# A change to a kernel

A Trainium2 kernel in raw Bass. Each change is traced through the code before it is run; then its result is given, and at the end why.

## The inputs

From the reference program:

~~~python
kernel_name = 'mk_adaln_d1_jaxref_r8_8e0eb6'
~~~

The reference program's inputs, by name, type and shape:

~~~text
L0_attn_x: float32 [8, 512, 128]
L0_attn_Wq: float32 [128, 128]
L0_attn_bq: float32 [128]
L0_attn_Wk: float32 [128, 128]
L0_attn_bk: float32 [128]
L0_attn_Wv: float32 [128, 128]
L0_attn_bv: float32 [128]
L0_attn_Wo: float32 [128, 128]
L0_attn_bo: float32 [128]
L0_attn_Wpk: float32 [128, 128]
L0_attn_bpk: float32 [128]
L0_attn_Wpq: float32 [128, 128]
L0_attn_bpq: float32 [128]
L0_attn_rel_emb: float32 [128, 128]
L0_ffn_gate_w: float32 [8, 128]
L0_ffn_expert_gate: float32 [8, 352, 128]
L0_ffn_expert_up: float32 [8, 352, 128]
L0_ffn_expert_down: float32 [8, 128, 352]
L0_ffn_shared_gate: float32 [352, 128]
L0_ffn_shared_up: float32 [352, 128]
L0_ffn_shared_down: float32 [128, 352]
L0_c: float32 [8, 128]
L0_wmod: float32 [128, 768]
~~~

## The kernel

This version passes the check below. Parts that the changes do not touch are left out, as marked.

~~~python
import numpy as np
import concourse.bass as bass
from concourse import mybir
from contextlib import ExitStack
F32 = mybir.dt.float32
BF16 = mybir.dt.bfloat16
ALU = mybir.AluOpType
ACT = mybir.ActivationFunctionType
AX = mybir.AxisListType
B, T, C = 8, 512, 128
H, D = 16, 8
P = 128
NB = T // P
R = P // D
NA = P // R
SPAN = 64
E, F = 8, 352
NE = E + 1
FC = [(0, 128), (128, 128), (256, 96)]
NF = len(FC)
# ... lines 21 to 37 stand in the diff
            return ctx.enter_context(nc.sbuf_tensor(name, shape, dt))
        def sem(name):
# ... lines 40 to 49 stand in the diff
        wu_sb = sb("wu_sb", [P, NE, F])
        wd_sb = sb("wd_sb", [P, NE, NF, C])
        c_sb = sb("c_sb", [P, B])
        mod_in = sb("mod_in", [P, B])
        id_sb = sb("id_sb", [P, P])
        place_sb = sb("place_sb", [P, R])
        own_sb = sb("own_sb", [P, H])
# ... lines 57 to 79 stand in the diff
        mx = sb("mx", [P, NB, NB])
        neg_max = sb("neg_max", [P, 2, NB])
# ... lines 82 to 88 left out
        ctxT, y_sb, x_res = rstd2, xc2, h2
        probs_flat = probs[:, :, :, :, :].rearrange("p s i n k -> p (s i n k)")
        pT_flat = pT_sb[:, :, :, :].rearrange("p i n q -> p (i n q)")
        hid = probs_flat[:, 0:2 * NF * T].rearrange("p (u t) -> p u t", t=T)
# ... lines 93 to 99 stand in the diff
        S = ps[:, 0:4, :]
        PT0, XB, VB = 4, 6, 7
        loads, tabs, parts_out = sem("loads"), sem("tabs"), sem("parts_out")
        ones_rows, rows_set = sem("ones_rows"), sem("rows_set")
        consts = sem("consts")
        setup_pe, setup_dve, setup_act = sem("setup_pe"), sem("setup_dve"), sem("setup_act")
        rows_out = sem("rows_out")
        chain, chain_prep, chain_setup = sem("chain"), sem("chain_prep"), sem("chain_setup")
        x_loaded, res_loaded, stacked, stored = sem("x_loaded"), sem("res_loaded"), sem("stacked"), sem("stored")
        mean1, cent1, sq1s, var1, rstd1s, h1s = (sem(n) for n in ("mean1", "cent1", "sq1s", "var1", "rstd1s", "h1s"))
        mean2, cent2, sq2s, var2, rstd2s, h2s = (sem(n) for n in ("mean2", "cent2", "sq2s", "var2", "rstd2s", "h2s"))
# ... lines 111 to 124 stand in the diff
            body(B - 1, True)
        block = ctx.enter_context(nc.Block())
        @block.sync
        def _(sp):
            for dst, src in ((rel_sb[:, 0, :], rel), (rel_sb[:, 1, :], rel_rev), (cols_sb[:, :], cols),
                             (w_in[:, 3, :], wpk), (w_in[:, 4, :], wpq), (c_sb[:, :], c),
# ... lines 131 to 151 stand in the diff
                    if not isinstance(value, int):
                        sp.compute_val(value)
                n1, n_stacked, n_heads, n_qk, n_ends = waits
                sp.wait_ge(qk_parts, n1)
                sp.wait_ge(stacked, n_stacked)
                for i in range(3):
                    sp.dma_start(parts_dram[i], part[i][:, :, :]).then_inc(parts_out, 16)
# ... lines 159 to 185 stand in the diff
            sp.wait_ge(stored, 16 * B)
        @block.tensor
# ... lines 188 to 194 stand in the diff
            last.then_inc(setup_pe, 1)
# ... lines 196 to 212 stand in the diff
                mm(ps[:, VB, :], w_in[:, 1, :], hT[:, :]).then_inc(k_ps, 1)
            def prep_v_ends(n):
                pe.wait_ge(qk_done, n + 1)
                for t in range(NB):
                    last = mm(ps[:, XB, t * P:(t + 1) * P], hT[:, t * P:(t + 1) * P], w_in[:, 2, :])
                last.then_inc(v_ps, 1)
                mm(ps[0:2 * H, VB, :], ends[:, 0, :], qk[:, 0, :]).then_inc(eq_ps, 1)
# ... lines 220 to 283 stand in the diff
                    pe.wait_ge(t_dve, b * (2 * H) + 2 * h + i - 1)
                elif h > 0:
                    pe.wait_ge(t_act, b * (2 * H) + 2 * (h - 1) + i + 1)
                for n in range(NB):
                    last = pe.transpose(ps[:, PT0 + i % 2, n * P:(n + 1) * P], probs[:, h % 2, i, n, :], id_sb[:, :])
                last.then_inc(t_ps, 1)
            def times_v(b, h, i):
# ... lines 291 to 296 left out
                for n in range(NB):
                    o = ((h % HG) * NB + i) * (D + 1)
                    last = mm(ps[:, VB, o:o + D + 1], pT_sb[:, i, n, :], v_sb[:, (i + n) % NB, h, :], n == 0, n == NB - 1)
                if i == NB - 1 and h % HG == HG - 1:
# ... lines 301 to 318 stand in the diff
                        transpose_probs(b, h - 1, 3)
                        times_v(b, h - 1, 2)
                        times_v(b, h - 1, 3)
                pe.wait_ge(ctx_done, (b + 1) * (H // HG))
                for i in range(NB):
                    last = pe.transpose(ps[:, PT0, i * P:(i + 1) * P], ctx_sb[:, i, :], id_sb[:, :])
                last.then_inc(ct_ps, 1)
                pe.wait_ge(ct_done, b + 1)
                mm(ps[:, PT0 + 1, :], w_in[:, 5, :], ctxT[:, :]).then_inc(wo_ps, 1)
                pe.wait_ge(x1_done, b + 1)
                mm(ps[:, PT0, :], ones_c[:, :], x1[:, :]).then_inc(mean2, 1)
                pe.wait_ge(sq2s, b + 1)
                mm(ps[:, PT0 + 1, :], ones_c[:, :], rstd2[:, :]).then_inc(var2, 1)
                pe.wait_ge(h2s, b + 1)
# ... lines 333 to 339 stand in the diff
                        if u >= 2:
                            pe.wait_ge(hid_done, b * (NE * NF) + u - 1)
                        mm(ps[0:fn, u % 2, :], wg_sb[:, e, f0:f0 + fn], h2[:, :])
                        mm(ps[0:fn, 2 + u % 2, :], wu_sb[:, e, f0:f0 + fn], h2[:, :]).then_inc(gu_ps, 1)
                def down(e):
# ... lines 345 to 349 left out
                    for t in range(NB):
                        for f, (f0, fn) in enumerate(FC):
                            last = mm(ps[:, PT0 + e % 2, t * C:(t + 1) * C], hid[0:fn, (e % 2) * NF + f, t * P:(t + 1) * P],
                                      wd_sb[0:fn, e, f, :], f == 0, f == NF - 1)
                    last.then_inc(dn_ps, 1)
                up(0)
                for e in range(NE):
                    if e + 1 < NE:
                        up(e + 1)
# ... lines 359 to 364 stand in the diff
                last.then_inc(at_ps, 1)
                pe.wait_ge(y_done, b + 1)
# ... lines 367 to 383 stand in the diff
            def body(b, last_batch):
                for h in range(H + 1):
                    if h < H:
                        act.wait_ge(max_done, b * H + h + 1)
                        for i in range(NB):
                            act.activation(probs[:, h % 2, i, :, :], S[:, :, i * P:(i + 1) * P], ACT.Exp,
                                           bias=neg_max[:, h % 2, i:i + 1]).then_inc(exp_done, 1)
# ... lines 391 to 397 stand in the diff
                    for f, (f0, fn) in enumerate(FC):
                        u = e * NF + f
# ... lines 400 to 404 left out
                for e in range(NE):
                    if e + 1 < NE:
# ... lines 407 to 432 stand in the diff
                ins.then_inc(chain_setup, 1)
                dve.wait_ge(chain_setup, done[0])
            dve.wait_ge(setup_pe, 1)
            link(dve.tensor_copy(mods[:, :, :].rearrange("p b i -> p i b"),
# ... lines 437 to 439 left out
            for i in (2, 5):
                g = mods[:, :, i]
                link(dve.tensor_scalar(mod_t[:, :, 0], g, 0.0, 2.0, ALU.is_ge, ALU.mult))
                link(dve.tensor_scalar(mod_t[:, :, 0], mod_t[:, :, 0], 1.0, None, ALU.subtract))
                link(dve.scalar_tensor_tensor(mod_t[:, :, 1], g, -1.0, g, ALU.mult, ALU.max))
                link(dve.tensor_scalar(mod_t[:, :, 1], mod_t[:, :, 1], 0.25, None, ALU.max))
# ... lines 446 to 464 stand in the diff
                ins.then_inc(chain_prep, 1)
                dve.wait_ge(chain_prep, n * CHAIN_PREP + pchain[0])
# ... lines 467 to 486 stand in the diff
                dve.wait_ge(k_ps, n + 1)
                dve.tensor_scalar(qk[:, 1, :], ps[:, VB, :], cols_sb[:, 1:2], None, ALU.add).then_inc(qk_done, 1)
            def prep_v_ends(n):
                dve.wait_ge(v_ps, n + 1)
                dve.tensor_tensor(v_sb[:, :, :, 0:D].rearrange("p n h d -> p n h d"),
                                  ps[:, XB, :].rearrange("p (n h d) -> p n h d", n=NB, h=H),
                                  bv_sb[:, :].rearrange("p (h d) -> p h d", h=H).unsqueeze(1).to_broadcast([P, NB, H, D]),
                                  ALU.add).then_inc(v_done, 1)
                dve.wait_ge(eq_ps, n + 1)
                dve.tensor_copy(ends_qk[:, 0, :], ps[0:2 * H, VB, :]).then_inc(eq_done, 1)
            def prep_ends_k(n):
                dve.wait_ge(ek_ps, n + 1)
                dve.tensor_copy(ends_qk[:, 1, :], ps[0:2 * H, XB, :]).then_inc(ek_done, 1)
# ... lines 500 to 528 stand in the diff
            def body(b, last_batch):
                count = [0]
                def link(ins):
                    count[0] += 1
                    ins.then_inc(chain, 1)
# ... lines 534 to 542 stand in the diff
                def copy_probs(h, i):
                    dve.wait_ge(t_ps, b * (H * NB) + h * NB + i + 1)
                    dve.tensor_copy(pT_sb[:, i, :, :].rearrange("p n q -> p (n q)"), ps[:, PT0 + i % 2, :]).then_inc(t_dve, 1)
                def context(g):
# ... lines 547 to 549 left out
                    for j in range(HG):
                        hs = slice((g * HG + j) * D, (g * HG + j + 1) * D)
                        last = dve.tensor_tensor(ctx_sb[:, :, hs], v[:, j * NB:(j + 1) * NB, 0:D],
                                                 rsum[:, j * NB:(j + 1) * NB].unsqueeze(2).to_broadcast([P, NB, D]), ALU.mult)
                    last.then_inc(ctx_done, 1)
                for h in range(H + 1):
# ... lines 556 to 569 stand in the diff
                dve.wait_ge(wo_ps, b + 1)
                link(dve.tensor_scalar(x1[:, :], ps[:, PT0 + 1, :], cols_sb[:, 4:5], mod_cur[:, 2:3], ALU.add, ALU.mult))
                dve.wait_ge(res_loaded, b * 16 + 16)
                dve.tensor_tensor(x1[:, :], x1[:, :], x_res[:, :], ALU.add).then_inc(x1_done, 1)
                dve.wait_ge(x1_done, b + 1)
                dve.wait_ge(mean2, b + 1)
                dve.tensor_tensor(xc2[:, :], x1[:, :], ps[:, PT0, :], ALU.subtract).then_inc(cent2, 1)
                dve.wait_ge(rstd2s, b * 2 + 2)
                link(dve.tensor_tensor(xc2[:, :], xc2[:, :], rstd2[:, :], ALU.mult))
                dve.tensor_scalar(h2[:, :], xc2[:, :], mod_cur[:, 4:5], mod_cur[:, 3:4], ALU.mult, ALU.add).then_inc(h2s, 1)
# ... lines 580 to 585 left out
                dve.tensor_tensor(gl[:, :, :], g1[:, :, :], wide_(gs[:, 0, :]), ALU.subtract).then_inc(gate_in, 1)
# ... lines 587 to 605 left out
                def hidden(e):
                    for f, (f0, fn) in enumerate(FC):
# ... lines 608 to 611 left out
                        dve.tensor_tensor(hid[0:fn, (e % 2) * NF + f, :], sg[0:fn, u % 2, :], ps[0:fn, 2 + u % 2, :],
                                          ALU.mult).then_inc(hid_done, 1)
                def add_expert(e):
# ... lines 615 to 617 left out
                    for t in range(NB):
# ... lines 619 to 621 left out
                        elif e < E:
                            last = dve.scalar_tensor_tensor(acc[:, t, :], src, comb[:, t, e:e + 1], acc[:, t, :], ALU.mult, ALU.add)
                    if e == E:
                        last = dve.tensor_tensor(acc[:, :, :], acc[:, :, :], ps[:, PT0 + e % 2, :].rearrange("p (t c) -> p t c", t=NB), ALU.add)
                    last.then_inc(acc_done, 1)
                n = b + 1
                after = {}
                if not last_batch:
                    def first(n):
                        link(dve.tensor_copy(mod_next[:, :], mods[:, bass.ds(b + 1, 1), :].rearrange("p a i -> p (a i)")))
# ... lines 632 to 641 stand in the diff
                        hidden(e + 1)
                    add_expert(e)
                    if e in after:
                        after[e](n)
                dve.wait_ge(at_ps, b + 1)
                dve.scalar_tensor_tensor(y_sb[:, :], ps[:, PT0 + 1, :], mod_cur[:, 5:6], x1[:, :], ALU.mult, ALU.add).then_inc(y_done, 1)
# ... lines 648 to 650 left out
def shape_constants():
    r = np.arange(P)
    return {
# ... lines 654 to 659 stand in the diff
    import numpy as _np
    import concourse.bacc as _bacc
    from concourse.bass_utils import run_bass_kernel_spmd as _run
    a = {k: _np.asarray(v) for k, v in inputs.items()}
# ... lines 664 to 682 stand in the diff
    ins = [nc.dram_tensor("in_" + k, v.shape, F32, kind="ExternalInput").ap() for k, v in arrays.items()]
    out = nc.dram_tensor("out", [B, C, T], F32, kind="ExternalOutput").ap()
    adaln_layer(nc, *ins, out)
    r = _run(nc, [{"in_" + k: v for k, v in arrays.items()}], core_ids=[0])
    return _np.ascontiguousarray(r.results[0]["out"].transpose(0, 2, 1))
~~~

## The check

Each version is built for the chip and then run in the instruction-level simulator with its race detector on. The run must end, and the outputs must be finite and agree with the reference within bounds. A version can fail by a data race, a semaphore race, a deadlock, NaN or inf, wrong values, a read of memory that it has not written, or a refusal by the build. The simulator fills memory that was never written with NaN and refuses most reads of bytes that still belong to an earlier tile. The race detector takes semaphore waits and drains, with what follows from them, as order. Queue order serves between TensorE's matmuls and transposes, except in the row-tile case below; on another engine it does not order a compute instruction's write after an earlier compute instruction's read, whatever the distance. It also counts as data races, when nothing orders them, two engines on one PSUM bank and 32-partition quadrant, reads included; two matmuls from different row tiles of one tiling mode into one bank and quadrant; and two Pool instructions in which different Q7 cores both read or both write the same 16 partitions, the cores being counted from each operand's start partition. A wait on an engine's compute instruction covers its earlier compute instructions. Most reads of SBUF or PSUM bytes last written under another tensor's name are refused, padding included.

## Change 1, to the kernel above

~~~diff
--- before.py
+++ after.py
@@ -21,17 +21,19 @@
 SCALE = float(1.0 / np.sqrt(np.float32(D * 3)))
 EPS = 1e-5
 EW = 256
-ZW = 48
+WIN = 256
+SLOTS = 4
+QUAD = 4
+CHUNKS = NB * H // QUAD
 HG = 4
-QK0, QK1 = 64, 64 + 6 * D
-LEFT0, RIGHT0 = QK0 - 6, QK1
-ROWS = QK1 + 6
-WL = {"c_mid": 240, "c_left": 64, "c_right": 64, "p_mid": 240, "p_left": 112, "p_right": 112}
-WS = {"c_mid": 16, "c_left": 64, "c_right": 144, "p_mid": 16, "p_left": 144, "p_right": 16}
-CHAIN = 48
+CONST = 64
+ROWS = CONST + 9
+TAB_V = (-48, -112)
+TAB_W = 176
+CHAIN = 96
 CHAIN_PREP = 9
-def adaln_layer(nc, x, wq, wk, wv, wo, wpk, wpq, rel, rel_rev, cols, q_cols, bv, gate_w, w_gate, w_up,
-                w_down, c, wmod, ident, place, own_head, index, out):
+def adaln_layer(nc, x, wq, wk, wv, wo, wpk, wpq, rel, rel_rev, cols, k_cols, bv, gate_w, w_gate, w_up,
+                w_down, c, wmod, ident, place, own_head, own_quad, skew_mask, index, out):
     ctx = ExitStack()
     with ctx:
         def sb(name, shape, dt=F32):
@@ -40,10 +42,11 @@
             return ctx.enter_context(nc.semaphore(name))
         parts_dram = nc.dram_tensor("parts", [3, P, 2, T], BF16, kind="Internal").ap()
         ends_dram = nc.dram_tensor("end_parts", [3, 2 * H, 2, T], BF16, kind="Internal").ap()
-        rows_dram = nc.dram_tensor("position_rows", [P, 6, EW], F32, kind="Internal")
+        skew_dram = nc.dram_tensor("c2p_windows", [H, NB, P, WIN], F32, kind="Internal")
+        rows_dram = nc.dram_tensor("position_rows", [P, 2, EW], F32, kind="Internal")
         w_in = sb("w_in", [P, 6, P])
         cols_sb = sb("cols_sb", [P, 6])
-        qcols = sb("qcols", [P, 2, H])
+        qcols = sb("qcols", [P, H])
         bv_sb = sb("bv_sb", [P, P])
         gw_sb = sb("gw_sb", [P, E])
         wg_sb = sb("wg_sb", [P, NE, F])
@@ -57,23 +60,29 @@
         index_sb = sb("index_sb", [P, E])
         ones_c = sb("ones_c", [P, P])
         eps_sb = sb("eps_sb", [P, 1])
-        wx = sb("wx", [P, 2, H, P])
-        tab = {k: sb("tab_" + k, [P, H, w]) for k, w in WL.items()}
+        own4_sb = sb("own4_sb", [P, QUAD])
+        mask_sb = sb("mask_sb", [P, P])
+        wx = sb("wx", [P, H, P])
+        tab = [sb(f"tab{side}", [P, H, TAB_W]) for side in range(2)]
+        pk_quad = sb("pk_quad", [P, QUAD, P])
         mods = sb("mods", [P, B, 6])
         mod_t = sb("mod_t", [P, B, 2])
         mod_cur = sb("mod_cur", [P, 6])
         mod_next = sb("mod_next", [P, 6])
         ends = sb("ends", [P, 2, 2 * H])
         x_in = sb("x_in", [P, T])
-        xc1, rstd1, hT = sb("xc1", [P, T]), sb("rstd1", [P, T]), sb("hT", [P, T])
+        norm1, hT = sb("norm1", [P, 2, T]), sb("hT", [P, T])
+        xc1, rstd1 = norm1[:, 0, :], norm1[:, 1, :]
         xc2, rstd2, h2 = sb("xc2", [P, T]), sb("rstd2", [P, T]), sb("h2", [P, T])
         qk = sb("qk", [P, 2, T])
         part = [sb(f"part{i}", [P, 2, T], BF16) for i in range(3)]
         e_part = [p[0:2 * H, :, :] for p in part]
         q_rows = sb("q_rows", [ROWS, H, T], BF16)
-        k_rows = sb("k_rows", [ROWS, H, T], BF16)
+        k_rows = [sb(f"k_rows{side}", [ROWS, H, T], BF16) for side in range(2)]
+        win = sb("win", [P, SLOTS, NB, WIN])
+        raw = sb("raw", [P, 2, QUAD, P])
+        c2p = sb("c2p", [P, 2, QUAD, P])
         v_sb = sb("v_sb", [P, NB, H, D + 1])
-        q_exp = sb("q_exp", [P, NB * NA * ZW])
         k_exp = sb("k_exp", [P, T])
         probs = sb("probs", [P, 2, NB, NB, P])
         pT_sb = sb("pT_sb", [P, NB, NB, P])
@@ -93,7 +102,8 @@
         ends_qk = probs_flat[0:2 * H, 2 * NF * T:(2 * NF + 2) * T].rearrange("p (u t) -> p u t", t=T)
         sg = pT_flat[:, 0:2 * T].rearrange("p (u t) -> p u t", t=T)
         acc = pT_flat[:, 2 * T:2 * T + NB * C].rearrange("p (n c) -> p n c", n=NB)
-        ext = probs_flat[:, 0:6 * EW].rearrange("p (i w) -> p i w", i=6)
+        ext = probs_flat[:, 0:2 * EW].rearrange("p (i w) -> p i w", i=2)
+        pos = probs_flat[:, 2 * EW:2 * EW + 2 * P].rearrange("p (i s) -> p i s", i=2)
         wm_sb = probs_flat[:, 6 * EW:6 * EW + 6 * P].rearrange("p (i n) -> p i n", i=6)
         rel_sb = pT_flat[:, 0:2 * P].rearrange("p (i n) -> p i n", i=2)
         ps = ctx.enter_context(nc.psum_tensor("ps", [P, 8, T], F32))
@@ -111,14 +121,20 @@
         q_ps, k_ps, v_ps, eq_ps, ek_ps = (sem(n) for n in ("q_ps", "k_ps", "v_ps", "eq_ps", "ek_ps"))
         qk_done, v_done, eq_done, ek_done = (sem(n) for n in ("qk_done", "v_done", "eq_done", "ek_done"))
         qk_parts, e_parts = sem("qk_parts"), sem("e_parts")
-        xq_ps, xk_ps, xq_done, xk_done = (sem(n) for n in ("xq_ps", "xk_ps", "xq_done", "xk_done"))
+        xk_ps, xk_done = sem("xk_ps"), sem("xk_done")
+        raw_ps, raw_done, mask_chain, c2p_done = (sem(n) for n in ("raw_ps", "raw_done", "mask_chain", "c2p_done"))
+        c2p_out = [sem(f"c2p_out{i}") for i in range(2)]
+        win_in = [sem(f"win_in{i}") for i in range(SLOTS)]
+        win_zero, zeroed = sem("win_zero"), sem("zeroed")
         s_ps, max_done, exp_done = sem("s_ps"), sem("max_done"), sem("exp_done")
         t_ps, t_dve, t_act, pv_ps, ctx_done = (sem(n) for n in ("t_ps", "t_dve", "t_act", "pv_ps", "ctx_done"))
         ct_ps, ct_done, wo_ps, x1_done = (sem(n) for n in ("ct_ps", "ct_done", "wo_ps", "x1_done"))
         lg_ps, gate_in, gate_exp, comb_done = (sem(n) for n in ("lg_ps", "gate_in", "gate_exp", "comb_done"))
         gu_ps, silu_done, hid_done, dn_ps, acc_done = (sem(n) for n in ("gu_ps", "silu_done", "hid_done", "dn_ps", "acc_done"))
         at_ps, y_done = sem("at_ps"), sem("y_done")
-        N_STACK = 24
+        N_STACK = 30
+        def raw_chunks(e):
+            return range((e - 5) * CHUNKS // 4, (e - 4) * CHUNKS // 4)
         def batches(eng, body):
             with eng.Fori(0, B - 1) as b:
                 body(b, False)
@@ -131,21 +147,25 @@
                              (wm_sb[:, :, :].rearrange("p i n -> p (i n)"), wmod), (id_sb[:, :], ident),
                              (own_sb[:, :], own_head), (w_in[:, 0, :], wq), (w_in[:, 1, :], wk),
                              (w_in[:, 2, :], wv), (w_in[:, 5, :], wo), (place_sb[:, :], place),
-                             (qcols[:, :, :], q_cols), (bv_sb[:, :], bv.partition_broadcast(P)),
+                             (qcols[:, :], k_cols), (bv_sb[:, :], bv.partition_broadcast(P)),
+                             (own4_sb[:, :], own_quad), (mask_sb[:, :], skew_mask),
                              (gw_sb[:, :], gate_w), (index_sb[:, :], index.partition_broadcast(P)),
                              (wg_sb[:, :, :], w_gate), (wu_sb[:, :, :], w_up),
                              (wd_sb[:, :, 0, :], w_down[0:P]), (wd_sb[:, :, 1, :], w_down[P:2 * P]),
                              (wd_sb[0:F - 2 * P, :, 2, :], w_down[2 * P:F])):
                 sp.dma_start(dst, src).then_inc(loads, 16)
             sp.dma_start(x_in[:, :], x[0, :, :]).then_inc(x_loaded, 16)
+            sp.wait_ge(win_zero, 1)
+            for h in range(H):
+                sp.dma_start(skew_dram.ap()[h].rearrange("n p w -> p n w"), win[:, h % SLOTS, :, :]).then_inc(zeroed, 16)
             sp.wait_ge(setup_dve, 4)
             sp.dma_start(rows_dram.ap(), ext).then_inc(rows_out, 16)
             sp.wait_ge(rows_out, 16)
-            for i, name in enumerate(("c_mid", "c_left", "c_right", "p_mid", "p_left", "p_right")):
+            for side in range(2):
                 for h in range(H):
-                    src = bass.AP(rows_dram, h * D * 6 * EW + i * EW + WS[name],
-                                  [[6 * EW, D], [-1, R], [1, WL[name]]])
-                    sp.dma_start(tab[name][:, h, :], src).then_inc(tabs, 16)
+                    src = bass.AP(rows_dram, (h * D * 2 + side) * EW + 128 + TAB_V[side],
+                                  [[2 * EW, D], [-1, R], [1, TAB_W]])
+                    sp.dma_start(tab[side][:, h, :], src).then_inc(tabs, 16)
             def stack_rows(n):
                 waits = n + 1, n * (16 * N_STACK), n * (H * NB), n * 96 + 48, n * 96 + 96
                 for value in waits:
@@ -159,27 +179,55 @@
                 sp.wait_ge(parts_out, n_qk)
                 sp.wait_ge(s_ps, n_heads)
                 for j, (iq, ik) in enumerate(((0, 0), (0, 1), (1, 0), (1, 1), (0, 2), (2, 0))):
-                    for rows, src in ((q_rows, parts_dram[iq, :, 0, :]), (k_rows, parts_dram[ik, :, 1, :])):
-                        sp.dma_start(rows[QK0 + D * j:QK0 + D * j + D, :, :],
+                    for rows, src in ((q_rows, parts_dram[iq, :, 0, :]), (k_rows[0], parts_dram[ik, :, 1, :]),
+                                      (k_rows[1], parts_dram[ik, :, 1, :])):
+                        sp.dma_start(rows[D * j:D * j + D, :, :],
                                      src.rearrange("(h d) t -> d h t", d=D)).then_inc(stacked, 16)
                 sp.wait_ge(e_parts, n1)
                 for i in range(3):
                     sp.dma_start(ends_dram[i], e_part[i]).then_inc(parts_out, 16)
                 sp.wait_ge(parts_out, n_ends)
                 for i in range(3):
-                    for side, row in enumerate((LEFT0, RIGHT0)):
+                    for side in range(2):
                         hs = slice(side * H, side * H + H)
-                        for rows, r, col in ((q_rows, row + i, 0), (k_rows, row + 3 + i, 1)):
+                        for rows, r, col in ((q_rows, CONST + 3 * side + i, 0), (k_rows[side], CONST + 6 + i, 1)):
                             sp.dma_start(rows[r:r + 1, :, :],
                                          ends_dram[i, hs, col, :].rearrange("(o h) t -> o h t", o=1)).then_inc(stacked, 16)
+            def load_window(h):
+                sp.dma_start(win[:, h % SLOTS, :, :], skew_dram.ap()[h].rearrange("n p w -> p n w")).then_inc(win_in[h % SLOTS], 16)
+            def store_c2p(n):
+                waits = [n * (16 * CHUNKS // 2) + (16 * CHUNKS // 2) * k // QUAD for k in (1, 4)]
+                counts = [n * CHUNKS + c + 1 for c in range(CHUNKS)]
+                for value in waits + counts:
+                    if not isinstance(value, int):
+                        sp.compute_val(value)
+                for c in range(CHUNKS):
+                    g, i = divmod(c, NB)
+                    sp.wait_ge(c2p_done, counts[c])
+                    dst = bass.AP(skew_dram, (g * QUAD * NB + i) * P * WIN,
+                                  [[WIN + 1, P], [NB * P * WIN, QUAD], [1, P]])
+                    sp.dma_start(dst, c2p[:, c % 2, :, :]).then_inc(c2p_out[c % 2], 16)
+                    if g == 2 and i == 0:
+                        for k in range(2):
+                            sp.wait_ge(c2p_out[k], waits[0])
+                        for h in range(SLOTS):
+                            load_window(h)
+                for k in range(2):
+                    sp.wait_ge(c2p_out[k], waits[1])
             sp.wait_ge(rows_set, 1)
             stack_rows(0)
+            sp.wait_ge(zeroed, 16 * H)
+            store_c2p(0)
             def body(b, last):
                 sp.dma_start(x_res[:, :], x[bass.ds(b, 1), :, :].rearrange("a p n -> p (a n)")).then_inc(res_loaded, 16)
+                for h in range(SLOTS, H):
+                    sp.wait_ge(max_done, b * H + h - SLOTS + 1)
+                    load_window(h)
                 if not last:
                     sp.wait_ge(cent1, b + 1)
                     sp.dma_start(x_in[:, :], x[bass.ds(b + 1, 1), :, :].rearrange("a p n -> p (a n)")).then_inc(x_loaded, 16)
                     stack_rows(b + 1)
+                    store_c2p(b + 1)
                 sp.wait_ge(y_done, b + 1)
                 sp.dma_start(out[bass.ds(b, 1), :, :].rearrange("a p n -> p (a n)"), y_sb[:, :]).then_inc(stored, 16)
             batches(sp, body)
@@ -188,7 +236,7 @@
         def _(pe):
             def mm(o, l, r_, start=True, stop=True):
                 return pe.matmul(o, l, r_, start=start, stop=stop)
-            pe.wait_ge(loads, 16 * 23)
+            pe.wait_ge(loads, 16 * 25)
             pe.wait_ge(setup_act, 1)
             for i in range(6):
                 last = mm(ps[:, 0, i * B:(i + 1) * B], wm_sb[:, i, :], mod_in[:, :], True, True)
@@ -196,17 +244,16 @@
             mm(ps[:, 1, 0:P], w_in[:, 3, :], rel_sb[:, 0, :]).then_inc(setup_pe, 1)
             mm(ps[:, 2, 0:P], w_in[:, 4, :], rel_sb[:, 1, :]).then_inc(setup_pe, 1)
             pe.wait_ge(consts, 2)
-            def expand_q(n, hn):
-                mm(ps[:, XB, :], wx[:, 0, hn, :], hT[:, :]).then_inc(xq_ps, 1)
-            def expand_k(n, hn):
-                mm(ps[:, XB, :], wx[:, 1, hn, :], hT[:, :]).then_inc(xk_ps, 1)
+            def expand_k(hn, bank):
+                mm(ps[:, bank, :], wx[:, hn, :], hT[:, :]).then_inc(xk_ps, 1)
             def prep_mean(n):
                 pe.wait_ge(x_loaded, n * 16 + 16)
-                pe.wait_ge(xk_done, n * H)
+                if not isinstance(n, int):
+                    pe.wait_ge(xk_done, n * H)
                 mm(ps[:, XB, :], ones_c[:, :], x_in[:, :]).then_inc(mean1, 1)
             def prep_var(n):
                 pe.wait_ge(sq1s, n + 1)
-                mm(ps[:, VB, :], ones_c[:, :], rstd1[:, :]).then_inc(var1, 1)
+                mm(ps[:, VB, :], ones_c[:, :], rstd1).then_inc(var1, 1)
             def prep_qk(n):
                 pe.wait_ge(h1s, n + 1)
                 mm(ps[:, XB, :], w_in[:, 0, :], hT[:, :]).then_inc(q_ps, 1)
@@ -220,64 +267,62 @@
             def prep_ends_k(n):
                 pe.wait_ge(v_done, n + 1)
                 mm(ps[0:2 * H, XB, :], ends[:, 1, :], qk[:, 1, :]).then_inc(ek_ps, 1)
-            def prep_x0q(n):
-                pe.wait_ge(ek_done, n + 1)
-                expand_q(n, 0)
-            def prep_x0k(n):
-                pe.wait_ge(xq_done, n * H + 1)
-                expand_k(n, 0)
-            pe.wait_ge(setup_dve, 4)
-            for stage in (prep_mean, prep_var, prep_qk, prep_v_ends, prep_ends_k, prep_x0q, prep_x0k):
+            def prep_expand(n):
+                pe.wait_ge(eq_done, n + 1)
+                expand_k(0, VB)
+            def prep_raw(n, c):
+                g, i = divmod(c, NB)
+                if c == 0:
+                    pe.wait_ge(ek_done, n + 1)
+                elif c == 1:
+                    pe.wait_ge(xk_done, n * H + 1)
+                else:
+                    pe.wait_ge(raw_done, n * CHUNKS + c - 1)
+                rows = slice(QUAD * D * g, QUAD * D * (g + 1))
+                mm(ps[:, XB + c % 2, :], qk[rows, 0, i * P:(i + 1) * P],
+                   pk_quad[rows, :, :].rearrange("p h s -> p (h s)")).then_inc(raw_ps, 1)
+            pe.wait_ge(setup_dve, 4 + QUAD)
+            for stage in (prep_mean, prep_var, prep_qk, prep_v_ends, prep_ends_k, prep_expand):
                 stage(0)
-            pe.wait_ge(tabs, 16 * 6 * H)
+            for c in range(CHUNKS):
+                prep_raw(0, c)
+            pe.wait_ge(tabs, 16 * 2 * H)
             def scores(b, h):
-                pe.wait_ge(xq_done, b * H + h + 1)
                 pe.wait_ge(xk_done, b * H + h + 1)
                 if h > 0:
                     pe.wait_ge(exp_done, b * (H * NB) + h * NB)
                 kx = k_exp[:, :].rearrange("p (n k) -> p n k", n=NB)
                 for n in (2, 1, 3, 0):
-                    order = [i for i in range(NB) if i != (0 if n == 3 else 3)]
-                    def base(i, start, stop):
+                    Sn = S[:, n, :].rearrange("p (i k) -> p i k", i=NB)
+                    def base(i, start, stop, keys=(0, P), side=None):
                         j = (i + n) % NB
-                        lo, hi = (QK0, QK1) if n == 0 else (0, QK1) if j < i else (QK0, ROWS)
-                        return mm(S[:, n, i * P:(i + 1) * P], q_rows[lo:hi, h, i * P:(i + 1) * P],
-                                  k_rows[lo:hi, h, j * P:(j + 1) * P], start, stop)
+                        side = side if side is not None else int(j > i)
+                        return mm(Sn[:, i, keys[0]:keys[1]], q_rows[:, h, i * P:(i + 1) * P],
+                                  k_rows[side][:, h, j * P + keys[0]:j * P + keys[1]], start, stop)
+                    if n == 0:
+                        for i in range(NB):
+                            base(i, i == 0, False, (0, SPAN), 0)
+                            base(i, False, False, (SPAN, P), 1)
+                        for a in range(NA):
+                            side = int(a >= NA // 2)
+                            v = -R * a - TAB_V[side]
+                            last = mm(Sn[:, :, R * a:R * a + R], tab[side][:, h, v:v + P], kx[:, :, R * a:R * a + R],
+                                      False, a == NA - 1)
+                        last.then_inc(s_ps, 1)
+                        continue
+                    wrap = 0 if n == 3 else NB - 1
+                    order = [i for i in range(NB) if i != wrap]
                     for i in order:
                         base(i, i == order[0], False)
-                    if n == 0:
-                        base(NB - 1, False, False)
-                    if n == 2:
-                        base(NB - 1, False, True).then_inc(s_ps, 1)
-                        continue
-                    Sn = S[:, n, :].rearrange("p (i k) -> p i k", i=NB)
-                    for a in range(NA):
-                        ks = slice(R * a, R * a + R)
-                        if n == 0:
-                            mm(Sn[:, :, ks], tab["p_mid"][:, h, 112 - R * a:240 - R * a], kx[:, :, ks], False, False)
-                        elif n == 1 and a < NA // 2:
-                            mm(Sn[64:128, 0:3, ks], tab["p_right"][:, h, 48 - R * a:112 - R * a], kx[:, 1:4, ks], False, False)
-                        elif n == 3 and a >= NA // 2:
-                            mm(Sn[0:64, 1:4, ks], tab["p_left"][:, h, 112 - R * a:176 - R * a], kx[:, 0:3, ks], False, False)
-                    jobs = []
-                    for i in range(NB):
-                        for a0 in range(2):
-                            for g in range(4):
-                                a = 2 * g + a0
-                                if n == 0:
-                                    jobs.append((i, g, a, 0, P, "c_mid", 112 - R * a))
-                                elif n == 3 and a < NA // 2 and i > 0:
-                                    jobs.append((i, g, a, 64 + R * a, P, "c_left", 0))
-                                elif n == 1 and a > NA // 2 - 1 and i < NB - 1:
-                                    jobs.append((i, g, a, 0, R * a - 48, "c_right", 112 - R * a))
-                    for m, (i, g, a, c0, c1, name, t0) in enumerate(jobs):
-                        A = i * NA + a
-                        w0 = 2 * ZW * (A // 2) + 32 * (A % 2)
-                        last = mm(Sn[32 * g:32 * g + 32, i, c0:c1], q_exp[:, w0:w0 + 32],
-                                  tab[name][:, h, t0:t0 + c1 - c0], False, n == 0 and m >= len(jobs) - 4)
-                    if n > 0:
-                        last = base(0 if n == 3 else NB - 1, False, True)
-                    last.then_inc(s_ps, 1)
+                    if n == 1:
+                        for a in range(NA // 2):
+                            ks, v = slice(R * a, R * a + R), SPAN - R * a - P - TAB_V[1]
+                            mm(Sn[SPAN:P, 0:NB - 1, ks], tab[1][:, h, v:v + SPAN], kx[:, 1:NB, ks], False, False)
+                    if n == 3:
+                        for a in range(NA // 2, NA):
+                            ks, v = slice(R * a, R * a + R), P - R * a - TAB_V[0]
+                            mm(Sn[0:SPAN, 1:NB, ks], tab[0][:, h, v:v + SPAN], kx[:, 0:NB - 1, ks], False, False)
+                    base(wrap, False, True).then_inc(s_ps, 1)
             def transpose_probs(b, h, i):
                 pe.wait_ge(exp_done, b * (H * NB) + h * NB + i + 1)
                 if i >= 2:
@@ -301,18 +346,16 @@
                     last.then_inc(pv_ps, 1)
             def body(b, last_batch):
                 pe.wait_ge(stacked, b * (16 * N_STACK) + 16 * N_STACK)
+                pe.wait_ge(raw_done, b * CHUNKS + CHUNKS)
                 for h in range(H + 1):
                     if h < H:
                         scores(b, h)
                     if h < H - 1:
-                        expand_q(b, h + 1)
+                        expand_k(h + 1, XB)
                     if h > 0:
                         transpose_probs(b, h - 1, 0)
                         transpose_probs(b, h - 1, 1)
                         times_v(b, h - 1, 0)
-                    if h < H - 1:
-                        pe.wait_ge(xq_done, b * H + h + 2)
-                        expand_k(b, h + 1)
                     if h > 0:
                         times_v(b, h - 1, 1)
                         transpose_probs(b, h - 1, 2)
@@ -333,7 +376,7 @@
                 for t in range(NB):
                     last = mm(ps[:, PT0, t * E:(t + 1) * E], h2[:, t * P:(t + 1) * P], gw_sb[:, :])
                 last.then_inc(lg_ps, 1)
-                preps = [] if last_batch else [prep_mean, prep_var, prep_qk, prep_v_ends, prep_ends_k, prep_x0q, prep_x0k]
+                preps = [] if last_batch else [prep_mean, prep_var, prep_qk, prep_v_ends, prep_ends_k]
                 def up(e):
                     for f, (f0, fn) in enumerate(FC):
                         u = e * NF + f
@@ -359,6 +402,11 @@
                     down(e)
                     if e < len(preps):
                         preps[e](b + 1)
+                        if preps[e] is prep_ends_k:
+                            prep_expand(b + 1)
+                    elif not last_batch:
+                        for c in raw_chunks(e):
+                            prep_raw(b + 1, c)
                 pe.wait_ge(acc_done, (b + 1) * NE)
                 for t in range(NB):
                     last = pe.transpose(ps[:, PT0 + 1, t * P:(t + 1) * P], acc[:, t, :], id_sb[:, :])
@@ -367,17 +415,24 @@
             batches(pe, body)
         @block.scalar
         def _(act):
-            act.wait_ge(loads, 16 * 23)
+            act.wait_ge(loads, 16 * 25)
             act.activation(mod_in[:, :], c_sb[:, :], ACT.Silu).then_inc(setup_act, 1)
             act.wait_ge(consts, 1)
             def norm(n, cent, sq, var, done, xc, rstd, src_bank):
                 act.wait_ge(cent, n + 1)
-                act.activation(rstd[:, :], xc[:, :], ACT.Square).then_inc(sq, 1)
+                act.activation(rstd, xc, ACT.Square).then_inc(sq, 1)
                 act.wait_ge(var, n + 1)
-                act.activation(rstd[:, :], ps[:, src_bank, :], ACT.Ln, bias=eps_sb[:, 0:1]).then_inc(done, 1)
+                act.activation(rstd, ps[:, src_bank, :], ACT.Ln, bias=eps_sb[:, 0:1]).then_inc(done, 1)
                 act.wait_ge(done, n * 2 + 1)
-                act.activation(rstd[:, :], rstd[:, :], ACT.Exp, scale=-0.5).then_inc(done, 1)
+                act.activation(rstd, rstd, ACT.Exp, scale=-0.5).then_inc(done, 1)
+            def copy_raw(n, c):
+                act.wait_ge(raw_ps, n * CHUNKS + c + 1)
+                if not isinstance(n, int) or c >= 2:
+                    act.wait_ge(c2p_done, n * CHUNKS + c - 1)
+                act.activation(raw[:, c % 2, :, :].rearrange("p h s -> p (h s)"), ps[:, XB + c % 2, :], ACT.Copy).then_inc(raw_done, 1)
             norm(0, cent1, sq1s, var1, rstd1s, xc1, rstd1, VB)
+            for c in range(CHUNKS):
+                copy_raw(0, c)
             def copy_probs(b, h, i):
                 act.wait_ge(t_ps, b * (H * NB) + h * NB + i + 1)
                 act.activation(pT_sb[:, i, :, :].rearrange("p n q -> p (n q)"), ps[:, PT0 + i % 2, :], ACT.Copy).then_inc(t_act, 1)
@@ -391,7 +446,7 @@
                     if h > 0:
                         copy_probs(b, h - 1, 2)
                         copy_probs(b, h - 1, 3)
-                norm(b, cent2, sq2s, var2, rstd2s, xc2, rstd2, PT0 + 1)
+                norm(b, cent2, sq2s, var2, rstd2s, xc2[:, :], rstd2[:, :], PT0 + 1)
                 act.wait_ge(gate_in, b + 1)
                 act.activation(gp[:, :, :], gl[:, :, :], ACT.Exp).then_inc(gate_exp, 1)
                 def silu(e):
@@ -407,26 +462,43 @@
                         silu(e + 1)
                     if not last_batch and e == 1:
                         norm(b + 1, cent1, sq1s, var1, rstd1s, xc1, rstd1, VB)
+                    if not last_batch and e >= 5:
+                        for c in raw_chunks(e):
+                            copy_raw(b + 1, c)
             batches(act, body)
         @block.gpsimd
         def _(pool):
-            for rows in (q_rows, k_rows):
-                pool.memset(rows[:, :, :], 1.0).then_inc(ones_rows, 1)
-            pool.wait_ge(ones_rows, 2)
-            for rows in (q_rows, k_rows):
-                last = pool.memset(rows[0:LEFT0, :, :], 0.0)
-            last.then_inc(rows_set, 1)
+            for rows in [q_rows] + k_rows:
+                pool.memset(rows[:, :, :], 0.0).then_inc(ones_rows, 1)
+            pool.wait_ge(ones_rows, 3)
+            pool.memset(q_rows[CONST:ROWS, :, :], 1.0)
+            pool.memset(k_rows[0][CONST:CONST + 3, :, :], 1.0)
+            pool.memset(k_rows[1][CONST:CONST + 6, :, :], 1.0).then_inc(ones_rows, 1)
+            pool.wait_ge(ones_rows, 4)
+            pool.memset(k_rows[1][CONST:CONST + 3, :, :], 0.0).then_inc(rows_set, 1)
+            def make_c2p(n, c):
+                pool.wait_ge(raw_done, n * CHUNKS + c + 1)
+                if not isinstance(n, int) or c >= 2:
+                    pool.wait_ge(c2p_out[c % 2], n * (16 * CHUNKS // 2) + (c // 2) * 16)
+                pool.tensor_tensor(c2p[:, c % 2, :, :], mask_sb[:, :].unsqueeze(1).to_broadcast([P, QUAD, P]),
+                                   raw[:, c % 2, :, 0:1].to_broadcast([P, QUAD, P]), ALU.mult).then_inc(mask_chain, 1)
+                pool.wait_ge(mask_chain, n * CHUNKS + c + 1)
+                pool.tensor_tensor(c2p[:, c % 2, :, :], c2p[:, c % 2, :, :], raw[:, c % 2, :, :], ALU.add).then_inc(c2p_done, 1)
+            pool.wait_ge(loads, 16 * 25)
+            for c in range(CHUNKS):
+                make_c2p(0, c)
+            with pool.Fori(1, B) as n:
+                for c in range(CHUNKS):
+                    make_c2p(n, c)
         @block.vector
         def _(dve):
             dve.memset(ones_c[:, :], 1.0 / C)
             dve.memset(v_sb[:, :, :, :], 1.0)
-            dve.memset(q_exp[:, :], 0.0)
+            dve.memset(win[:, :, :, :], 0.0).then_inc(win_zero, 1)
             dve.memset(eps_sb[:, :], EPS).then_inc(consts, 1)
-            dve.wait_ge(loads, 16 * 23)
-            for i in range(2):
-                last = dve.tensor_copy(wx[:, i, :, :].rearrange("p h (d r) -> p (h d) r", r=R),
-                                       w_in[:, i, :].unsqueeze(2).to_broadcast([P, P, R]))
-            last.then_inc(consts, 1)
+            dve.wait_ge(loads, 16 * 25)
+            dve.tensor_copy(wx[:, :, :].rearrange("p h (d r) -> p (h d) r", r=R),
+                            w_in[:, 1, :].unsqueeze(2).to_broadcast([P, P, R])).then_inc(consts, 1)
             done = [0]
             def link(ins):
                 done[0] += 1
@@ -446,19 +518,23 @@
                 link(dve.tensor_tensor(g, mod_t[:, :, 0], mod_t[:, :, 1], ALU.mult))
             link(dve.tensor_copy(mod_next[:, :], mods[:, 0, :]))
             dve.wait_ge(setup_pe, 3)
-            for k, (lead, col) in enumerate(((64, 2), (65, 3))):
-                row = ext[:, 3 * k, :]
-                link(dve.tensor_scalar(row[:, lead:lead + P], ps[:, 1 + k, 0:P], cols_sb[:, col:col + 1], None, ALU.add))
-                first, final = row[:, lead:lead + 1], row[:, lead + P - 1:lead + P]
-                link(dve.tensor_copy(row[:, 0:lead], first.to_broadcast([P, lead])))
-                link(dve.tensor_copy(row[:, lead + P:EW], final.to_broadcast([P, EW - lead - P])))
-                left, right = (first, final) if k == 0 else (final, first)
-                link(dve.tensor_scalar(ext[:, 3 * k + 1, :], row, left, None, ALU.subtract))
-                link(dve.tensor_scalar(ext[:, 3 * k + 2, :], row, right, None, ALU.subtract))
-                for side, end in enumerate((left, right)):
-                    dve.tensor_scalar(ends[:, k, side * H:(side + 1) * H], own_sb[:, :], end,
-                                      None if k == 0 else SCALE, ALU.mult,
-                                      *(() if k == 0 else (ALU.mult,))).then_inc(setup_dve, 1)
+            for k, col in enumerate((2, 3)):
+                link(dve.tensor_scalar(pos[:, k, :], ps[:, 1 + k, 0:P], cols_sb[:, col:col + 1], None, ALU.add))
+            end = [[pos[:, 0, 0:1], pos[:, 0, P - 1:P]], [pos[:, 1, P - 1:P], pos[:, 1, 0:1]]]
+            for k, scale in enumerate((1.0, SCALE)):
+                for side in range(2):
+                    dve.tensor_scalar(ends[:, k, side * H:(side + 1) * H], own_sb[:, :], end[k][side], scale,
+                                      ALU.mult, ALU.mult)
+            lead = EW // 2 - SPAN + 1
+            for side in range(2):
+                row = ext[:, side, :]
+                link(dve.tensor_scalar(row[:, lead:lead + P], pos[:, 1, :], end[1][side], None, ALU.subtract))
+                dve.tensor_copy(row[:, 0:lead], row[:, lead:lead + 1].to_broadcast([P, lead])).then_inc(setup_dve, 1)
+                dve.tensor_copy(row[:, lead + P:EW], row[:, lead + P - 1:lead + P].to_broadcast([P, EW - lead - P])).then_inc(setup_dve, 1)
+            link(dve.tensor_copy(mod_t[:, 0, 0:1], end[0][1]))
+            link(dve.tensor_scalar(pos[:, 0, :], pos[:, 0, :], mod_t[:, 0, 0:1], None, ALU.subtract))
+            for j in range(QUAD):
+                dve.tensor_scalar(pk_quad[:, j, :], pos[:, 0, :], own4_sb[:, j:j + 1], None, ALU.mult).then_inc(setup_dve, 1)
             pchain = [0]
             def step(ins, n):
                 pchain[0] += 1
@@ -467,20 +543,20 @@
             def prep_centre(n):
                 pchain[0] = 0
                 dve.wait_ge(mean1, n + 1)
-                dve.tensor_tensor(xc1[:, :], x_in[:, :], ps[:, XB, :], ALU.subtract).then_inc(cent1, 1)
+                dve.tensor_tensor(xc1, x_in[:, :], ps[:, XB, :], ALU.subtract).then_inc(cent1, 1)
             def prep_norm(n):
                 dve.wait_ge(rstd1s, n * 2 + 2)
-                step(dve.tensor_tensor(xc1[:, :], xc1[:, :], rstd1[:, :], ALU.mult), n)
-                dve.tensor_scalar(hT[:, :], xc1[:, :], mod_next[:, 1:2], mod_next[:, 0:1], ALU.mult, ALU.add).then_inc(h1s, 1)
-            def split(parts, src, n, waits, done_sem):
+                step(dve.tensor_tensor(xc1, xc1, rstd1, ALU.mult), n)
+                dve.tensor_scalar(hT[:, :], xc1, mod_next[:, 1:2], mod_next[:, 0:1], ALU.mult, ALU.add).then_inc(h1s, 1)
+            def split(parts, src, rest, n, waits, done_sem):
                 dve.wait_ge(parts_out, waits)
                 for i in range(3):
-                    ins = dve.tensor_copy(parts[i], src)
+                    ins = dve.tensor_copy(parts[i], src if i == 0 else rest)
                     if i == 2:
                         ins.then_inc(done_sem, 1)
                         return
                     step(ins, n)
-                    step(dve.tensor_tensor(src, src, parts[i], ALU.subtract), n)
+                    step(dve.tensor_tensor(rest, src if i == 0 else rest, parts[i], ALU.subtract), n)
             def prep_qk(n):
                 dve.wait_ge(q_ps, n + 1)
                 dve.tensor_scalar(qk[:, 0, :], ps[:, XB, :], cols_sb[:, 0:1], SCALE, ALU.add, ALU.mult)
@@ -500,29 +576,23 @@
             def prep_split_qk(n):
                 dve.wait_ge(ek_ps, n + 1)
                 dve.wait_ge(qk_done, n + 1)
-                split([p[:, :, :] for p in part], qk[:, :, :], n, n * 96, qk_parts)
+                split([p[:, :, :] for p in part], qk[:, :, :], norm1[:, :, :], n, n * 96, qk_parts)
             def prep_split_ends(n):
                 dve.wait_ge(eq_done, n + 1)
                 dve.wait_ge(ek_done, n + 1)
-                split(e_part, ends_qk, n, n * 96 + 48, e_parts)
+                split(e_part, ends_qk, ends_qk, n, n * 96 + 48, e_parts)
             place_b = place_sb[:, :].unsqueeze(1).to_broadcast([P, T // R, R])
-            def expand_q(n, h):
-                dve.wait_ge(xq_ps, n * H + h + 1)
-                dve.scalar_tensor_tensor(q_exp[:, :].rearrange("p (a z) -> p a z", z=ZW)[:, :, 0:R],
-                                         ps[:, XB, :].rearrange("p (a r) -> p a r", r=R), qcols[:, 0, h:h + 1],
-                                         place_b, ALU.add, ALU.mult).then_inc(xq_done, 1)
-            def expand_k(n, h):
+            def expand_k(n, h, bank):
                 dve.wait_ge(xk_ps, n * H + h + 1)
                 dve.scalar_tensor_tensor(k_exp[:, :].rearrange("p (a r) -> p a r", r=R),
-                                         ps[:, XB, :].rearrange("p (a r) -> p a r", r=R), qcols[:, 1, h:h + 1],
+                                         ps[:, bank, :].rearrange("p (a r) -> p a r", r=R), qcols[:, h:h + 1],
                                          place_b, ALU.add, ALU.mult).then_inc(xk_done, 1)
             prep_centre(0)
             prep_norm(0)
             prep_qk(0)
             prep_v_ends(0)
             prep_ends_k(0)
-            expand_q(0, 0)
-            expand_k(0, 0)
+            expand_k(0, 0, VB)
             prep_split_qk(0)
             prep_split_ends(0)
             assert pchain[0] == 9, pchain
@@ -534,9 +604,18 @@
                     dve.wait_ge(chain, b * CHAIN + count[0])
                 link(dve.tensor_copy(mod_cur[:, :], mods[:, bass.ds(b, 1), :].rearrange("p a i -> p (a i)")))
                 def head_max(h):
+                    w = win[:, h % SLOTS, :, :]
+                    dve.wait_ge(win_in[h % SLOTS], b * (16 * H // SLOTS) + 16 * (h // SLOTS) + 16)
                     for m, n in enumerate((2, 1, 3, 0)):
                         dve.wait_ge(s_ps, b * (H * NB) + h * NB + m + 1)
-                        ins = dve.tensor_reduce(mx[:, n, :], S[:, n, :].rearrange("p (i k) -> p i k", i=NB), AX.X, ALU.max)
+                        Sn = S[:, n, :].rearrange("p (i k) -> p i k", i=NB)
+                        if n == 1:
+                            link(dve.tensor_tensor(Sn[:, 0:NB - 1, 0:SPAN], Sn[:, 0:NB - 1, 0:SPAN], w[:, 0:NB - 1, SPAN + P:WIN], ALU.add))
+                        elif n == 3:
+                            link(dve.tensor_tensor(Sn[:, 1:NB, SPAN:P], Sn[:, 1:NB, SPAN:P], w[:, 1:NB, 0:SPAN], ALU.add))
+                        elif n == 0:
+                            link(dve.tensor_tensor(Sn, Sn, w[:, :, SPAN:SPAN + P], ALU.add))
+                        ins = dve.tensor_reduce(mx[:, n, :], Sn, AX.X, ALU.max)
                     link(ins)
                     dve.tensor_reduce(neg_max[:, h % 2, :], mx[:, :, :].rearrange("p n i -> p i n"), AX.X, ALU.max,
                                       negate=True).then_inc(max_done, 1)
@@ -556,14 +635,12 @@
                     if h < H:
                         head_max(h)
                     if h < H - 1:
-                        expand_q(b, h + 1)
+                        expand_k(b, h + 1, XB)
                     if h > HG and (h - 1) % HG == 0:
                         context((h - 1) // HG - 1)
                     if h > 0:
                         copy_probs(h - 1, 0)
                         copy_probs(h - 1, 1)
-                    if h < H - 1:
-                        expand_k(b, h + 1)
                 context(H // HG - 1)
                 dve.wait_ge(ct_ps, b + 1)
                 dve.tensor_copy(ctxT[:, :], ps[:, PT0, :]).then_inc(ct_done, 1)
@@ -632,10 +709,9 @@
                         prep_centre(n)
                     def fifth(n):
                         prep_ends_k(n)
+                        expand_k(n, 0, VB)
                         prep_split_qk(n)
-                    after = {0: first, 1: prep_norm, 2: prep_qk, 3: prep_v_ends, 4: fifth,
-                             5: lambda n: expand_q(n, 0), 6: lambda n: expand_k(n, 0),
-                             7: prep_split_ends}
+                    after = {0: first, 1: prep_norm, 2: prep_qk, 3: prep_v_ends, 4: fifth, 5: prep_split_ends}
                 hidden(0)
                 for e in range(NE):
                     if e + 1 < NE:
@@ -654,6 +730,8 @@
         "ident": np.eye(P, dtype=np.float32),
         "place": ((r % R)[:, None] == np.arange(R)[None, :]).astype(np.float32) * np.float32(SCALE),
         "own_head": ((r // D)[:, None] == np.arange(H)[None, :]).astype(np.float32),
+        "own_quad": ((r // D % QUAD)[:, None] == np.arange(QUAD)[None, :]).astype(np.float32),
+        "skew_mask": -(r[:, None] + r[None, :] < P).astype(np.float32),
         "index": np.arange(E, dtype=np.float32) - E,
     }
 def kernel(**inputs):
@@ -664,19 +742,19 @@
     at = {k[8:]: v for k, v in a.items() if k.startswith("L0_attn_")}
     ff = {k[7:]: v for k, v in a.items() if k.startswith("L0_ffn_")}
     const = shape_constants()
-    bias_dr = lambda v: _np.repeat(v.reshape(H, D).T, R, axis=0)
     up = lambda e, s: _np.concatenate([e, s[None]]).transpose(2, 0, 1)
     arrays = {
         "x": at["x"].transpose(0, 2, 1),
         "wq": at["Wq"].T, "wk": at["Wk"].T, "wv": at["Wv"].T, "wo": at["Wo"].T,
         "wpk": at["Wpk"].T, "wpq": at["Wpq"].T, "rel": at["rel_emb"].T, "rel_rev": at["rel_emb"][::-1].T,
         "cols": _np.stack([at["bq"], at["bk"], at["bpk"], at["bpq"], at["bo"], at["bo"]], axis=1),
-        "q_cols": _np.stack([bias_dr(at["bq"]), bias_dr(at["bk"])], axis=1),
+        "k_cols": _np.repeat(at["bk"].reshape(H, D).T, R, axis=0),
         "bv": at["bv"], "gate_w": ff["gate_w"].T,
         "w_gate": up(ff["expert_gate"], ff["shared_gate"]), "w_up": up(ff["expert_up"], ff["shared_up"]),
         "w_down": _np.concatenate([ff["expert_down"], ff["shared_down"][None]]).transpose(2, 0, 1),
         "c": a["L0_c"].T, "wmod": a["L0_wmod"],
-        "ident": const["ident"], "place": const["place"], "own_head": const["own_head"], "index": const["index"],
+        "ident": const["ident"], "place": const["place"], "own_head": const["own_head"],
+        "own_quad": const["own_quad"], "skew_mask": const["skew_mask"], "index": const["index"],
     }
     arrays = {k: _np.ascontiguousarray(v) for k, v in arrays.items()}
     nc = _bacc.Bacc("TRN2", target_bir_lowering=False, num_devices=1)
~~~

### Trace

1. Hunks in order.
- Constants: `WIN`=256, `SLOTS`=4, `QUAD`=4, `CHUNKS`=16, `CONST`=64, `ROWS`=73, `TAB_W`=176, `CHAIN`=96.
- DRAM `skew_dram` [16,4,128,256]; `rows_dram` two rows.
- SBUF: new `own4_sb`, `mask_sb`, `pk_quad`, `norm1`, two `k_rows`, `win`, `raw`, `c2p`; `wx`, `tab`, `qcols` shrink; `q_exp` goes.
- Views `ext`, `pos` in `probs_flat`.
- Semaphores: `xq_*` go; `raw_ps`, `raw_done`, `mask_chain`, `c2p_done`, `c2p_out`, `win_in`, `win_zero`, `zeroed` come; `N_STACK`=30.
- SP: 25 loads, zeroing, table DMAs, `stack_rows`, `load_window`, `store_c2p`.
- PE: `expand_k` with a bank, `prep_raw` on banks 6/7, new `scores`.
- ACT `copy_raw`; Pool memsets and `make_c2p`.
- DVE: setup rewritten, `split` with `rest`, window adds in `head_max`.
- Host: new arrays.

2. SBUF bytes per partition.
- wg+wu 25344, wd 13824, w_in 3072, id/ones/bv/mask 2048, wx 8192, tab 22528, pk_quad 2048: 77056.
- x_in, norm1, hT, xc2, rstd2, h2 14336; qk 4096; part 6144; q_rows and k_rows 49152; win 16384; raw and c2p 8192: 98304.
- v_sb 2304, k_exp 2048, probs 16384, pT_sb 8192: 28928. Small tensors add about 1000.
- Sum ≈205.3 KB. `x1` and `ctx_sb` (lines left out) add about 4096, giving ≈209.4 KB plus gate tiles.
- The Trainium skill, "SBUF — State Buffer", gives about 208 KiB usable (212992). The margin is near 3.5 KB, and the left-out allocations prevent an exact total.

3. Counts.
- Loads 23+2=25.
- `stacked`: 6×3+3×2×2=30.
- `tabs`: 32 DMAs, `16 * 2 * H`.
- `CHAIN`: three more links per head, 48+48=96.
- `setup_dve`: four from `ext`, four from `pk_quad`. SP waits for 4, PE for 8. The `ends` writes precede these increments.
- Semaphores grow by nine net.
- `raw_chunks(5..8)` gives 0–3, 4–7, 8–11, 12–15.

4. Setup on DVE. `pos` covers columns 512–768 of `probs_flat` and `wm_sb` starts at 1536, so they are disjoint. The `ends` writes read `pos[:, 0, ...]` unlinked, and `pos[:, 0, :]` is rewritten later. Is that a write after an unordered read? The linked `row[:, lead:lead + P]` ops and `link(dve.tensor_copy(mod_t...))` wait in between, covering earlier DVE instructions. Table source offset: side 0 starts at 80, and reaches 65..255; side 1 starts at 16, and reaches 1..191. Both stay inside 256.

5. Row-tile matmuls. `prep_raw` uses `qk[rows]` at partitions 0, 32, 64, 96 with K=32. Chunks 2 and 4 share bank 6 from different row tiles. `pe.wait_ge(raw_done, n*CHUNKS + c - 1)` at c=4 needs 3, the copy of chunk 2, which waited on `raw_ps` 3. That orders them.
- Chunk 0 on XB waits `ek_done`; chunk 1 on VB waits `xk_done` n·16+1, the DVE read of VB.
- `prep_expand` writes VB after `eq_done`.
- `qk` is no longer overwritten by `split`, since `rest` is `norm1`.

6. raw/c2p ring. `copy_raw` c waits `c2p_done` c−1, meaning Pool finished chunk c−2. `make_c2p` c=2 waits `c2p_out[0]` ≥16; n=1, c=0 waits 128, eight DMAs. Could the wait be met ambiguously? Each slot's next DMA needs `c2p_done`, which follows that wait, so only one is in flight. `waits[0]` = n·128+32 is tested at c=8, after Pool waited for 64 on slot 0 and 48 on slot 1. It is already passed and covers chunks 0–3, heads 0–3. Pool operands all start at partition 0, and `mask_chain` separates the pair.

7. Skew store. The destination offset is p·257+s within a 32768-element block; the maximum is 127·257+127=32766, in bounds. Row p, column p+s reaches at most 254. `zeroed` ≥256 precedes `store_c2p(0)`, and `win_zero` covers the source. The zeroing reads of `win` finish before any `load_window`.

8. Window slots.
- In `body(b)`, the load of h waits `max_done` b·16+h−3, which covers head h−4's reads of the slot.
- The `win_in` wait is b·64+16·(h//4)+16, one DMA in flight per slot.
- For batch b+1, `store_c2p` overwrites DRAM read by batch b's loads and reloads slots 0–3. `stack_rows(b+1)` first waits `qk_parts` b+2, a DVE instruction after all `head_max` of batch b. Those waited on `win_in`, so both hazards close.
- Deadlock? SP reaches `store_c2p` after `e_parts` (DVE at e=5). Pool chunk 2 needs the store, ACT chunk 4 needs Pool chunk 2, PE chunk 4 (e=6) needs ACT chunk 2. ACT chunks 0–3 at e=5 need PE raw chunks after `down(5)`; chunk 2 needs Pool chunk 0 only. DVE's `add_expert(5)` needs `silu(6)` (through `hidden(6)`) and `down(5)`, which come earlier on ACT and PE. No cycle appears.

9. Removed q expansion: its `xq_done` waits go, including the mid-head one before `expand_k`.
- PE `expand_k(h+1, XB)` overwrites XB, read by DVE's `expand_k(h)`. `scores(b,h)` waited `xk_done` b·16+h+1, covering it. For h=0 the ACT raw copies are covered by `raw_done` b·16+16.
- DVE writes `k_exp` after `xk_ps`, a matmul after all of `scores(h)`; the Trainium skill, "PSUM — Partial Sum Buffer", states that matmuls complete in program order.
- `prep_mean(b+1)` waits `xk_done` 16(b+1), the last XB read.
- `expand_k(n,0,VB)` writes `k_exp` long after attention.

10. S banks. DVE adds to banks 1, 3 and 0, each after its single `s_ps` increment; both PSUM references of the add are the same region, with one PSUM input. ACT's exp waits `max_done`. PE's next head waits `exp_done`, which follows it. The first matmul per bank carries `start`; later `base` blocks use disjoint columns and overwrite where bits are clear. For n=0 the halves (0,64) and (64,128) are disjoint, and table matmuls add on top. The DVE writes leave stale bits only until the next `start`.

11. Constant rows. q rows 64–69 hold end terms and 70–72 ones. `k_rows[0]` has ones at 64–66; `k_rows[1]` has ones at 67–69 only. Rows 70–72 hold k end terms, and rows 48–63 are zero. The memsets start at partition 64, with waits between overlapping ones.

12. Values.
- c2p: `raw` is q·(pk[s]−pk[127]). Column j of the window maps to s=j−p, and key kk of the diagonal block sits at j=64+kk, so s=kk−p+64.
- With mask −1 where p+s<128, i.e. j<128 would need j=p+s. That matches: keys kk<64 use side 0, whose end is pk[0], and subtracting `raw[...,0]` gives q·(pk[s]−pk[0]).
- Off-window zeros equal the clamped end. n=1: j=192+kk gives s=kk+128−p+64, side 1. n=3: j=kk−64, s=kk−128−p+64, side 0, j<128. All consistent.
- p2c: `tab[side][(d,r),u]` = ext[128+V+u−r]. For n=0, u=−16a−V+p gives 128+p−kk. n=1: query 64+p', index 128+(64+p')−128−kk; v runs 48..0. n=3: v=176−16a, 48..0, index 256+p−kk, at most 255. `lead`=65 is unchanged from the old p row.

13. Weighing. No certain fault was found. The remaining risks are the thin SBUF margin of step 2, builder limits on SP's extra register values and the Pool loop, and orderings in left-out lines. The riskiest new access is the `store_c2p(b+1)` overwrite of `skew_dram` and `win`, closed by `sp.wait_ge(qk_parts, n1)`. The version is expected to pass.

Verdict before the run: it passes the check (chance of passing: 62 in 100).

### Result

The version failed with a data race.

~~~text
RaceCondition: Serialization hazard (Pool instruction with Q7 core 0 writing SBUF partitions 64-79 then Pool instruction with Q7 core 4 writing SBUF partitions 64-79): the earlier instruction is Pool instruction #11 and engine Pool is only synchronized with Pool instructions through #10 when the current instruction issues; two Q7 cores both reading, or both writing, the same 16 SBUF partitions at the same time can corrupt data and hang the Pool engine (seen on trn2 hardware). Make the Pool engine wait for the earlier instruction's completion before it issues the current one.
Earlier instruction:
I-4825 :  PL Memset wait:S[ones_rows]>=4 out=[dt.bfloat16@k_rows1_set+524288:[[8192, 3], [1, 8192]]] mode=Const constant=0  update:S[rows_set]++1
Current instruction:
I-4828 :  PL TensorTensor wait:S[raw_done]>=1 out=[dt.float32@c2p_set:[[1024, 128], [1, 512]]] in=[dt.float32@mask_sb_set:[[128, 128], [0, 4], [1, 128]], dt.float32@raw_set:[[1024, 128], [128, 4], [0, 128]]] op=AluOpType.mult  update:S[mask_chain]++1
~~~

## Trying a fix

The message pairs I-4825, the last memset, on `k_rows[1][CONST:CONST + 3, :, :]`, with I-4828, the first `tensor_tensor` of `make_c2p(0, 0)`. `CONST` is 64 and Q7 cores are counted from an operand's start partition, so core 0 writes 64-79 in the memset. `c2p` starts at partition 0, so core 4 writes the same 16 partitions. The waits on `loads` and `raw_done` imply no completion of the memset, and Pool never waits on its `rows_set`. The new `make_c2p` calls, placed after memsets starting at 64, set the fault off. Pool must wait for `rows_set` once before them; that covers the earlier memsets too. Among the memsets, `ones_rows` 3 and 4 already separate the core changes, and all later Pool operands start at 0.

~~~diff
--- before.py
+++ after.py
@@ -485,4 +485,5 @@
                 pool.wait_ge(mask_chain, n * CHUNKS + c + 1)
                 pool.tensor_tensor(c2p[:, c % 2, :, :], c2p[:, c % 2, :, :], raw[:, c % 2, :, :], ALU.add).then_inc(c2p_done, 1)
+            pool.wait_ge(rows_set, 1)
             pool.wait_ge(loads, 16 * 25)
             for c in range(CHUNKS):
~~~

The last memset alone raises `rows_set`, to 1, so the wait orders every memset before the first `c2p` write. It depends on nothing but Pool's own earlier work, so no deadlock can follow, and no count or buffer grows. SP still sees the same value. The run stopped early, so a later ordering slip in the skew ring, the window loads or the left-out lines, or a wrong value, could still show; the recounted waits there appear closed. Chance of passing: 77 in 100.

The patched version passed the check.

The run confirms that one wait cures the fault; on a chip the patched version was not run. It gives up only the overlap of the last memset with the first `make_c2p`. No other printed place needs mending. The first try says "`ones_rows` 3 and 4 already separate the core changes": only the wait for 3 does, since the memsets on both sides of the wait for 4 start at partition 64.

## Why change 1 failed

The check's rule on Q7 cores decides: different cores writing the same 16 partitions need a wait, even for different tensors. Before the change, every Pool memset started at partition 0, and no other Pool instruction followed them. The Trainium skill, "GPSIMD Engine Reference", confirms that consecutive Pool instructions are no barrier between cores. The message reports corruption and hangs on trn2. On a chip. The harm was not run here.

The trace in hindsight. Step 6 went wrong with "Pool operands all start at partition 0, and `mask_chain` separates the pair." That holds inside `make_c2p` only. Step 11 noted "The memsets start at partition 64, with waits between overlapping ones", which fits the constant-row memsets (the three whole-tensor ones start at partition 0), but it looked at nothing after the last one.

No step compared the first `make_c2p` instruction with its predecessor on the Pool queue. The check's rule on Q7 cores was printed, and so was the Pool block. Setting start partition 64 beside start partition 0, and looking for a wait between them, would have shown the fault.

Step 3 miscounted semaphores: two go (`xq_ps`, `xq_done`) and twelve come, which is ten net, not nine. Step 12 gave a wrong range for n=3: `v` = 176−16a with a from 4 to 7 runs 112..64, not 48..0; the slice ends at 176 at most, inside `TAB_W`. Neither slip bears on the failure. The SBUF and builder risks of step 13 did not arise, since the patched version was built and passed.

To carry over. When a change adds Pool instructions or moves the start partition of one of their operands, compare the operands' start partitions with those of the earlier Pool instructions, not only the nearest one. Where they differ and different cores both write (or both read) a common group of 16 partitions, look for a wait on the Pool queue that follows the earlier instruction's completion, even if the tensors differ.
